# Expert stage of the routed feed-forward: bias handling, PSUM use of the down projection per chunk, gather/scatter order, and placement of expert 0 and 1 work among the token look-ups

A Trainium2 kernel in raw Bass, reviewed for correctness before it was run.

## The reference

~~~python
import numpy as np
import jax
import jax.numpy as jnp
def _softmax(x, axis=-1):
    return jax.nn.softmax(x, axis=axis)
def _gelu(x):
    return jax.nn.gelu(x, approximate=True)
def _silu(x):
    return jax.nn.silu(x)
def _sigmoid(x):
    return jax.nn.sigmoid(x)
def _layernorm(x, axis=-1, eps=1e-05):
    m = jnp.mean(x, axis=axis, keepdims=True)
    v = jnp.var(x, axis=axis, keepdims=True)
    return (x - m) / jnp.sqrt(v + eps)
def _scatter_add(tgt, idx, src, axis=0):
    return tgt.at[idx].add(src)
def _segment_sum(src, seg, n):
    return jax.ops.segment_sum(src, seg, n)
kernel_name = 'mk_metaformer_d1_conv_nhwc512_r4_4f874f'
def setup_inputs(seed: int=0):
    np.random.seed(seed)
    _w = jnp.asarray
    def _rec_inputs():
        import jax
        import jax.numpy as jnp
        _gk = jax.random.key(seed)
        x = -0.0003929 + 0.9999 * jax.random.normal(jax.random.fold_in(_gk, 1), (8, 16, 16, 128), jnp.float32)
        return x
    x = _rec_inputs()
    def _L0_conv_setup():
        import jax, jax.numpy as jnp
        import numpy as np
        HEADS = 8
        DIM_HEAD = 16
        LN_EPS = 1e-05
        def _layernorm(x, gamma, beta):
            mu = jnp.mean(x, axis=-1, keepdims=True)
            var = jnp.mean(jnp.square(x - mu), axis=-1, keepdims=True)
            return (x - mu) * jax.lax.rsqrt(var + LN_EPS) * gamma + beta
        key = jax.random.key(seed)
        k1, k2 = jax.random.split(key)
        B, L, W, C = (8, 16, 16, 128)
        inner = HEADS * DIM_HEAD
        x = jax.random.normal(k1, (B, L, W, C), dtype=jnp.float32)
        w_qkv = jax.random.normal(k2, (C, 3 * inner), dtype=jnp.float32) * 0.02
        q_gamma = jnp.ones((DIM_HEAD,), dtype=jnp.float32)
        q_beta = jnp.zeros((DIM_HEAD,), dtype=jnp.float32)
        k_gamma = jnp.ones((DIM_HEAD,), dtype=jnp.float32)
        k_beta = jnp.zeros((DIM_HEAD,), dtype=jnp.float32)
        return {'x': x, 'w_qkv': w_qkv, 'q_gamma': q_gamma, 'q_beta': q_beta, 'k_gamma': k_gamma, 'k_beta': k_beta}
    _L0_conv_all = _L0_conv_setup()
    _L0_conv_in = {k: v for k, v in _L0_conv_all.items() if k in ('w_qkv', 'q_gamma', 'q_beta', 'k_gamma', 'k_beta')}
    del _L0_conv_all
    def _L0_ffn_setup():
        import jax, jax.numpy as jnp
        import numpy as np
        DIM = 128
        NE = 8
        TOPK = 2
        CF = 1.2
        HID = 4 * DIM
        B, S = (8, 1024)
        key = jax.random.key(seed)
        ks = jax.random.split(key, 4)
        s = 0.02
        return {'x': jax.random.normal(ks[0], (B, S, DIM), jnp.float32), 'gate_w': jax.random.normal(ks[1], (NE, DIM), jnp.float32) * s, 'gate_b': jnp.zeros((NE,), jnp.float32), 'w1': jax.random.normal(ks[2], (NE, DIM, HID), jnp.float32) * s, 'b1': jnp.zeros((NE, HID), jnp.float32), 'w2': jax.random.normal(ks[3], (NE, HID, DIM), jnp.float32) * s, 'b2': jnp.zeros((NE, DIM), jnp.float32)}
    _L0_ffn_all = _L0_ffn_setup()
    _L0_ffn_in = {k: v for k, v in _L0_ffn_all.items() if k in ('gate_w', 'gate_b', 'w1', 'b1', 'w2', 'b2')}
    del _L0_ffn_all
    return {'x': x, 'L0_conv_w_qkv': _L0_conv_in['w_qkv'], 'L0_conv_q_gamma': _L0_conv_in['q_gamma'], 'L0_conv_q_beta': _L0_conv_in['q_beta'], 'L0_conv_k_gamma': _L0_conv_in['k_gamma'], 'L0_conv_k_beta': _L0_conv_in['k_beta'], 'L0_ffn_gate_w': _L0_ffn_in['gate_w'], 'L0_ffn_gate_b': _L0_ffn_in['gate_b'], 'L0_ffn_w1': _L0_ffn_in['w1'], 'L0_ffn_b1': _L0_ffn_in['b1'], 'L0_ffn_w2': _L0_ffn_in['w2'], 'L0_ffn_b2': _L0_ffn_in['b2']}
def reference(x, L0_conv_w_qkv, L0_conv_q_gamma, L0_conv_q_beta, L0_conv_k_gamma, L0_conv_k_beta, L0_ffn_gate_w, L0_ffn_gate_b, L0_ffn_w1, L0_ffn_b1, L0_ffn_w2, L0_ffn_b2):
    import jax
    import jax.numpy as jnp
    def _L0_conv_ref(x, w_qkv, q_gamma, q_beta, k_gamma, k_beta):
        import jax, jax.numpy as jnp
        import numpy as np
        HEADS = 8
        DIM_HEAD = 16
        LN_EPS = 1e-05
        def _layernorm(x, gamma, beta):
            mu = jnp.mean(x, axis=-1, keepdims=True)
            var = jnp.mean(jnp.square(x - mu), axis=-1, keepdims=True)
            return (x - mu) * jax.lax.rsqrt(var + LN_EPS) * gamma + beta
        B, L, W, C = x.shape
        n = L * W
        xf = x.reshape(B, n, C)
        qkv = xf @ w_qkv
        q, k, v = jnp.split(qkv, 3, axis=-1)
        def to_heads(t):
            return t.reshape(B, n, HEADS, DIM_HEAD).transpose(0, 2, 1, 3)
        q, k, v = (to_heads(q), to_heads(k), to_heads(v))
        q = _layernorm(q, q_gamma, q_beta)
        k = _layernorm(k, k_gamma, k_beta)
        dots = jnp.einsum('bhnd,bhne->bhde', k, v)
        out = jnp.einsum('bhnd,bhde->bhne', q, dots) * (1.0 / n)
        out = out.transpose(0, 2, 1, 3).reshape(B, L, W, HEADS * DIM_HEAD)
        return out
    def _L0_ffn_ref(x, gate_w, gate_b, w1, b1, w2, b2):
        import jax, jax.numpy as jnp
        import numpy as np
        DIM = 128
        NE = 8
        TOPK = 2
        CF = 1.2
        HID = 4 * DIM
        B, S = (8, 1024)
        Bq, Sq, D = x.shape
        T = Bq * Sq
        cap = int(CF * T / NE)
        xf = x.reshape(T, D)
        probs = jax.nn.softmax(xf @ gate_w.T + gate_b, axis=-1)
        topw, topi = jax.lax.top_k(probs, TOPK)
        onehot = jax.nn.one_hot(topi, NE, dtype=topw.dtype)
        w_te = jnp.einsum('tk,tke->te', topw, onehot)
        routed = onehot.sum(axis=1) > 0
        wm = jnp.where(routed, w_te, -1.0)
        sel_w, sel_idx = jax.lax.top_k(wm.T, cap)
        sel_w = jnp.maximum(sel_w, 0.0)
        xg = xf[sel_idx]
        h = jax.nn.gelu(jnp.einsum('ecd,edh->ech', xg, w1) + b1[:, None, :], approximate=False)
        out = jnp.einsum('ech,ehd->ecd', h, w2) + b2[:, None, :]
        weighted = out * sel_w[..., None]
        of = jnp.zeros((T, D), x.dtype).at[sel_idx.reshape(-1)].add(weighted.reshape(-1, D))
        return of.reshape(Bq, Sq, D)
    def _gn(v, G=32, eps=1e-05):
        B_, H_, W_, C_ = v.shape
        g = v.reshape(B_, H_, W_, G, C_ // G)
        m = jnp.mean(g, axis=(1, 2, 4), keepdims=True)
        s = jnp.var(g, axis=(1, 2, 4), keepdims=True)
        return ((g - m) / jnp.sqrt(s + eps)).reshape(v.shape)
    def _ln_c(v, eps=1e-06):
        m = jnp.mean(v, axis=-1, keepdims=True)
        s = jnp.var(v, axis=-1, keepdims=True)
        return (v - m) / jnp.sqrt(s + eps)
    def _ln_t(v, eps=1e-05):
        m = jnp.mean(v, axis=-1, keepdims=True)
        s = jnp.var(v, axis=-1, keepdims=True)
        return (v - m) / jnp.sqrt(s + eps)
    def _to_tokens(v):
        B_, H_, W_, C_ = v.shape
        return v.reshape(B_, H_ * W_, C_)
    def _from_tokens(t, like):
        return t.reshape(like.shape)
    x = x + _L0_conv_ref(_ln_c(x), L0_conv_w_qkv, L0_conv_q_gamma, L0_conv_q_beta, L0_conv_k_gamma, L0_conv_k_beta)
    t = _to_tokens(x)
    t = t + _L0_ffn_ref(_ln_t(t), L0_ffn_gate_w, L0_ffn_gate_b, L0_ffn_w1, L0_ffn_b1, L0_ffn_w2, L0_ffn_b2)
    x = _from_tokens(t, x)
    return x
_drawn_inputs = setup_inputs
def setup_inputs(seed=0):
    import zlib
    import numpy as np
    out = dict(_drawn_inputs(seed))
    spreads = {'L0_conv_q_gamma': (1.0, 0.534),
     'L0_conv_q_beta': (0.0, 0.704),
     'L0_conv_k_gamma': (1.0, 0.2),
     'L0_conv_k_beta': (0.0, 0.8),
     'L0_ffn_gate_b': (0.0, 0.8),
     'L0_ffn_b1': (0.0, 0.8),
     'L0_ffn_b2': (0.0, 0.434)}
    factors = {'L0_ffn_gate_w': 2.836, 'L0_ffn_w1': 5.593, 'L0_ffn_w2': 5.106}
    for name, (base, spread) in spreads.items():
        noise = np.random.default_rng([zlib.crc32(name.encode()), seed]).standard_normal(out[name].shape)
        drawn = base * np.exp(spread * noise) if base else spread * noise
        out[name] = jnp.asarray(drawn.astype(out[name].dtype))
    for name, factor in factors.items():
        out[name] = (out[name] * factor).astype(out[name].dtype)
    return out
~~~

## The kernel before

This version passed the check below.

Parts that the change does not touch are left out, as marked.

~~~python
from contextlib import ExitStack
import numpy as np
import concourse.bass as bass
from concourse import mybir
F32 = mybir.dt.float32
F16 = mybir.dt.float16
BF16 = mybir.dt.bfloat16
I32 = mybir.dt.int32
U16 = mybir.dt.uint16
U32 = mybir.dt.uint32
ALU = mybir.AluOpType
ACT = mybir.ActivationFunctionType
AX = mybir.AxisListType.X
P = 128
HEADS, DH = 8, 16
TOPK = 2
CAP_FACTOR = 1.2
LN_C_EPS, LN_H_EPS, LN_T_EPS = 1e-6, 1e-5, 1e-5
UPPER_DIGITS = (3, 3, 4, 4)
LOWER_DIGITS = (3, 3, 3, 3, 4)
def build(nc, x, w_qkv, q_gamma, q_beta, k_gamma, k_beta, gate_w, gate_b, w1, b1, w2, b2, out):
    B, L, W, C = x.shape
    N = L * W
    T = B * N
    E, _, HID = w1.shape
    NT = T // P
    TPB = N // P
    HC = HID // P
    CAP = int(CAP_FACTOR * T / E)
    CHUNKS = [(c * P, min(P, CAP - c * P)) for c in range(-(-CAP // P))]
    NC = len(CHUNKS)
    LAST, HALF = NC - 1, P // 2
    assert CHUNKS[LAST][1] <= HALF and E % 2 == 0
    TE = NT * E
    ROW = C + E
    MAJ = 16
    SUB = P // MAJ
    CM = NC * SUB
    ROUNDS = [(half, sum(ds[i + 1:]), d) for half, ds in enumerate((UPPER_DIGITS, LOWER_DIGITS)) for i, d in enumerate(ds)]
    NR = len(ROUNDS)
    CAND = 2 ** max(d for _, _, d in ROUNDS) - 1
    CUTS = (0, 3 * NT // 8, 3 * NT // 4, NT)
    LEAD = 6
    X_PARTS = [(0, 1), (1, 2), (2, B // 2), (B // 2, B)]
    def part_of(b):
        return next(n for n, (_, end) in enumerate(X_PARTS) if b < end)
    assert C == P and TE == P and HEADS * DH == C
    x_d = x.rearrange("b l w c -> (b l w) c").rearrange("(t p) c -> p t c", p=P)
    out_rows = out.rearrange("b l w c -> (b l w) c")
    out_d = out_rows.rearrange("(t p) c -> p t c", p=P)
    table = nc.dram_tensor("table", [T, ROW], F32, kind="Internal").ap()
    table_d = table.rearrange("(t p) c -> p t c", p=P)
    with ExitStack() as ctx:
        def sb(name, shape, dt=F32):
            return ctx.enter_context(nc.sbuf_tensor(name, shape, dt))
        def sem(name):
            return ctx.enter_context(nc.semaphore(name))
        x_sb = sb("x_sb", [P, NT, C])
        wqkv = sb("wqkv", [C, 3 * C])
        vecs = sb("vecs", [P, 4, DH])
        gate_rows = sb("gate_rows", [E, C])
        gate_bias = sb("gate_bias", [P, E])
        b1_rows = sb("b1_rows", [E * HC, P])
        b2_sb = sb("b2_sb", [P, E, C])
        w1_sb = sb("w1_sb", [C, E, HID])
        w2_sb = sb("w2_sb", [P, E, HC, C])
# ... lines 67 to 147 left out
        fits = sb("fits", [P, E, NT])
        capped = sb("capped", [P, E, NT])
        taken = sb("taken", [P, E, NT])
        pos = sb("pos", [P, E, NT])
        slot = sb("slot", [P, TE], I32)
        maj = sb("maj", [P, TE], I32)
        cm = sb("cm", [P, TE], I32)
        oh_maj = sb("oh_maj", [P, E, NT, MAJ], F16)
        oh_tok = sb("oh_tok", [P, E, NT, MAJ], F16)
        oh_cm = sb("oh_cm", [P, E, NT, CM], F16)
        grid = sb("grid", [MAJ, E, CM], F16)
        index = sb("index", [P, E, NC + 1], U32)
        PAIR_ROWS = 2 * LAST + 1
        xg = kv[:, :, :].rearrange("p t c -> p (t c)")[:, 0:E // 2 * PAIR_ROWS * ROW].rearrange(
            "p (g n r) -> p g n r", g=E // 2, n=PAIR_ROWS)
        gelu_first = sb("gelu_first", [P, 1])
        xgT = sb("xgT", [C, 2, CAP])
        hid = sb("hid", [P, 2, HC, CAP])
        yb = sb("yb", [P, 2, NC, C])
        y = q_work[:, :, :].rearrange("p a t -> p (a t)")[:, 0:E * NC * C].rearrange(
            "p (e n c) -> p e n c", e=E, n=NC)
        banks = [ctx.enter_context(nc.psum_tensor(f"bank{i}", [P, 512], F32)) for i in range(8)]
        ps_T, ps_q, ps_kv, ps_d, ps_o, ps_T1, ps_qss, misc = banks
        ps_logit = misc[:, 0:TE]
        ps_small = misc[:, 256:512]
        ps_run = banks[1][:, 0:2 * TE]
        ps_total = banks[1][:, 2 * TE:2 * TE + E]
        ps_h = [banks[1], banks[2], banks[3], banks[4]]
        ps_x = banks[0]
        ps_ys = [banks[5], banks[7]]
        ps_grid = banks[6]
        ps_cnt = banks[7]
        x_in = [sem(f"x_in{n}") for n in range(len(X_PARTS))]
        wqkv_in, vecs_in, gate_in, b_in, w1_in, w2_in = (sem(n) for n in (
            "wqkv_in", "vecs_in", "gate_in", "b_in", "w1_in", "w2_in"))
        pool_step, dve_step = sem("pool_step"), sem("dve_step")
        ident_ready, const_ready, warm_ready = sem("ident_ready"), sem("const_ready"), sem("warm_ready")
# ... lines 185 to 198 left out
        compared, summed, member_ready, run_done = (
            sem("compared"), sem("summed"), sem("member_ready"), sem("run_done"))
        onehot_ready, grid_done, grid_ready, index_done, index_ready = (
            sem("onehot_ready"), sem("grid_done"), sem("grid_ready"), sem("index_done"), sem("index_ready"))
        pair_gathered = [sem(f"pair_gathered{g}") for g in range(E // 2)]
        gathered = [sem(f"gathered{e}") for e in range(E)]
        xgT_done, xgT_ready, h_done, h_ready, y_done, y_ready = (
            sem("xgT_done"), sem("xgT_ready"), sem("h_done"), sem("h_ready"), sem("y_done"), sem("y_ready"))
        table_out, out_init = sem("table_out"), sem("out_init")
        added = [sem(f"added{e}") for e in range(E)]
        block = ctx.enter_context(nc.Block())
        def img(b):
            return slice(b * TPB, (b + 1) * TPB)
        def cols(b):
            return slice(b * N, (b + 1) * N)
        def xg_chunk(e, c):
            if c < LAST:
                return xg[:, e // 2, e % 2 * LAST + c, :]
            at = e % 2 * HALF
            return xg[at:at + CHUNKS[LAST][1], e // 2, 2 * LAST, :]
        STEPS = B + 5
        def live(b):
            return 0 <= b < B
        @block.sync
        def _(sp):
            for n, (b0, b1_) in enumerate(X_PARTS):
                part = slice(b0 * TPB, b1_ * TPB)
                sp.dma_start(x_sb[:, part, :], x_d[:, part, :]).then_inc(x_in[n], 16)
                if n == 0:
                    sp.dma_start(wqkv[:, :], w_qkv).then_inc(wqkv_in, 16)
                if n == 1:
                    for k, v in enumerate((q_gamma, q_beta, k_gamma, k_beta)):
                        sp.dma_start(vecs[:, k, :], v.partition_broadcast(P)).then_inc(vecs_in, 16)
                    sp.dma_start(gate_rows[:, :], gate_w).then_inc(gate_in, 16)
            sp.dma_start(gate_bias[:, :], gate_b.partition_broadcast(P)).then_inc(gate_in, 16)
            sp.dma_start(b1_rows[:, :], b1.rearrange("e (c p) -> (e c) p", p=P)).then_inc(b_in, 16)
            sp.dma_start(w1_sb[:, :, :], w1.rearrange("e c h -> c e h")).then_inc(w1_in, 16)
            sp.dma_start(w2_sb[:, :, :, :].rearrange("p e c d -> p (e c) d"),
                         w2.rearrange("e (c p) d -> p (e c) d", p=P)).then_inc(w2_in, 16)
            sp.dma_start(b2_sb[:, :, :].rearrange("p e c -> p (e c)"),
                         b2.rearrange("e c -> (e c)").partition_broadcast(P)).then_inc(b_in, 16)
            for b in range(B):
                sp.wait_ge(x1_ready, b + 1)
                sp.dma_start(out_d[:, img(b), :], x1[:, img(b), :]).then_inc(out_init, 16)
            sp.wait_ge(x2_ready, NT)
            sp.wait_ge(routed_ready, 1)
            sp.dma_start(table_d, rows[:, :, :]).then_inc(table_out, 16)
            sp.wait_ge(out_init, 16 * B)
            sp.wait_ge(table_out, 16)
            for e in range(E):
                sp.wait_ge(added[e], 16 * NC)
        @block.gpsimd
        def _(pool):
# ... lines 252 to 268 left out
            link(pool.affine_select(out=hm, in_=hm, compare_op=ALU.is_ge, fill=0.0, base=DH - 1,
                                    pattern=[[DH, HEADS], [0, DH]], channel_multiplier=-1))
            pool.tensor_scalar(head_mean[:, :], head_mask[:, :], 1.0 / N, None, ALU.mult).then_inc(const_ready, 1)
            def late_constants():
                link(pool.memset(upto[:, :], 0.0))
# ... lines 274 to 288 left out
            def scale_k(b):
                def by_head(a):
                    return a.rearrange("p t (h d) -> p t h d", d=DH)
                pool.wait_ge(kv_copied, 4 * b + 2)
                pool.wait_ge(kqrstd_ready, b + 1)
                if b == 0:
                    pool.wait_ge(vec_ready, 1)
                link(pool.tensor_tensor(by_head(kn[:, img(b), :]), by_head(kv[:, img(b), 0:C]),
                                        kq_rstd[:, img(b), 0, :].unsqueeze(3).broadcast_to([P, TPB, HEADS, DH]), ALU.mult))
                pool.tensor_tensor(kn[:, img(b), :], kn[:, img(b), :],
                                   vec_rows[:, 2, :, :].rearrange("p h d -> p (h d)").unsqueeze(1).broadcast_to([P, TPB, C]),
                                   ALU.mult).then_inc(kn_ready, 1)
            def residual(b):
                pool.wait_ge(o_used, b + 1)
                pool.tensor_tensor(x1[:, img(b), :], att[:, img(b), :], xb[:, img(b), :], ALU.add).then_inc(x1_ready, 1)
            for s in range(STEPS):
                if live(s - 3):
                    residual(s - 3)
                if live(s - 1):
                    scale_k(s - 1)
            late_constants()
            def gather(e):
                pool.wait_ge(index_ready, e + 1)
                if e == 0:
                    pool.wait_ge(table_out, 16)
                for c in range(LAST):
                    pool.indirect_dma_start(
                        out=xg_chunk(e, c), out_offset=None, in_=table,
                        in_offset=bass.IndirectOffsetOnAxis(ap=index[:, e, c:c + 1], axis=0)).then_inc(gathered[e], 16)
                if e % 2 == 0:
                    n = HALF + CHUNKS[LAST][1]
                    pool.wait_ge(index_ready, e + 2)
                    pool.indirect_dma_start(
                        out=xg[0:n, e // 2, 2 * LAST, :], out_offset=None, in_=table,
                        in_offset=bass.IndirectOffsetOnAxis(ap=index[0:n, e + 1, NC:NC + 1], axis=0)
                    ).then_inc(pair_gathered[e // 2], 16)
            def scatter(e):
                if e == 0:
                    pool.wait_ge(out_init, 16 * B)
                else:
                    pool.wait_ge(added[e - 1], 16 * NC)
                pool.wait_ge(y_ready, e + 1)
                for c, (_, n) in enumerate(CHUNKS):
                    pool.indirect_dma_start(
                        out=out_rows, out_offset=bass.IndirectOffsetOnAxis(ap=index[0:n, e, c:c + 1], axis=0),
                        in_=y[0:n, e, c, :], in_offset=None, compute_op=ALU.add).then_inc(added[e], 16)
            for e in range(LEAD):
                gather(e)
            for e in range(E):
                if e + LEAD < E:
                    gather(e + LEAD)
                scatter(e)
        @block.scalar
        def _(act):
            def copy_xT(b):
                act.wait_ge(T_done, b + 1)
                act.activation(xT[:, cols(b)], ps_T[:, 0:N], ACT.Copy).then_inc(T_copied, 1)
            def token_std(b):
                act.wait_ge(var_ready, b + 1)
                act.activation(std[:, img(b)], mv[:, img(b), 1], ACT.Sqrt, bias=eps[:, 0:1]).then_inc(std_ready, 1)
            act.wait_ge(const_ready, 1)
            token_std(0)
            copy_xT(0)
            for s in range(STEPS):
                if live(s + 1):
                    copy_xT(s + 1)
                if live(s - 1):
                    act.wait_ge(kqvar_ready, s)
                    act.activation(kq_std[:, img(s - 1), :, :], kq_var[:, img(s - 1), :, :], ACT.Sqrt,
                                   bias=zero1[:, :]).then_inc(kqstd_ready, 1)
                if live(s):
                    act.wait_ge(q_done, s + 1)
                    act.activation(qsqT[:, cols(s)], ps_q[:, 0:N], ACT.Square).then_inc(q_copied, 1)
                    act.activation(qT[:, cols(s)], ps_q[:, 0:N], ACT.Copy).then_inc(q_copied, 1)
                    src = ps_kv[:, :].rearrange("p (t c) -> p t c", t=TPB)
                    act.wait_ge(kv_done, s + 1)
                    act.activation(ksq[:, img(s), :], src[:, :, 0:C], ACT.Square).then_inc(kv_copied, 1)
                    act.activation(kv[:, img(s), 0:C], src[:, :, 0:C], ACT.Copy).then_inc(kv_copied, 1)
                    act.wait_ge(rstd_ready, s + 1)
                    for i in range(TPB):
                        t = s * TPB + i
                        act.activation(kv[:, t, C:2 * C], src[:, i, C:2 * C], ACT.Copy,
                                       scale=rstd[:, t:t + 1]).then_inc(kv_copied, 1)
                if live(s + 1):
                    token_std(s + 1)
                if live(s - 4):
                    act.wait_ge(T1_done, s - 3)
                    act.activation(x1T[:, cols(s - 4)], ps_T1[:, 0:N], ACT.Copy).then_inc(T1_copied, 1)
            act.wait_ge(var2_ready, 1)
            act.activation(std2[:, :], mv2[:, :, 1], ACT.Sqrt, bias=eps[:, 1:2]).then_inc(std2_ready, 1)
            act.wait_ge(shifted_ready, 1)
            act.activation(expd[:, :, :], shifted[:, :, :], ACT.Exp).then_inc(exp_ready, 1)
            act.wait_ge(shift2_ready, 1)
            for t in range(NT):
                act.activation(rows[:, t, 0:C], x1[:, t, :], ACT.Identity, bias=shift2[:, t:t + 1],
                               scale=rstd2[:, t:t + 1]).then_inc(x2_ready, 1)
            def tokens_in(e):
                act.wait_ge(xgT_done, e + 1)
                act.activation(xgT[:, e % 2, :], ps_x[:, 0:CAP], ACT.Copy).then_inc(xgT_ready, 1)
            act.activation(gelu_first[:, :], eps[:, 0:1], ACT.Gelu)
            tokens_in(0)
            for e in range(E):
                if e == 1:
                    tokens_in(1)
                for c in range(HC):
                    act.wait_ge(h_done, HC * e + c + 1)
                    if e >= 2 and c == 0:
                        act.wait_ge(y_done, e - 1)
                    act.activation(hid[:, e % 2, c, :], ps_h[c][:, 0:CAP], ACT.Gelu,
                                   bias=b1T[:, e * HC + c:e * HC + c + 1]).then_inc(h_ready, 1)
        @block.vector
        def _(dve):
            steps = [0]
            def link(ins):
                steps[0] += 1
                ins.then_inc(dve_step, 1)
                dve.wait_ge(dve_step, steps[0])
            def stats(b):
                dve.wait_ge(x_in[part_of(b)], 16)
                for t in range(b * TPB, (b + 1) * TPB):
                    ins = dve.bn_stats(stat[:, t, :], x_sb[:, t, :])
                link(ins)
                for t in range(b * TPB, (b + 1) * TPB):
                    ins = dve.bn_aggr(mv[:, t, :], stat[:, t, :])
                ins.then_inc(var_ready, 1)
            def stats_rest(b):
                dve.wait_ge(var_ready, b + 1)
                dve.tensor_scalar(eps_var[:, img(b)], mv[:, img(b), 1], LN_C_EPS, LN_H_EPS, ALU.add, ALU.mult)
                dve.wait_ge(std_ready, b + 1)
                dve.reciprocal(rstd[:, img(b)], std[:, img(b)]).then_inc(rstd_ready, 1)
# ... lines 419 to 421 left out
            dve.tensor_copy(w_h[:, 2 * C:3 * C], wqkv[:, 2 * C:3 * C])
            link(dve.tensor_reduce(w_sum[:, :], wv, AX, ALU.add))
            dve.scalar_tensor_tensor(w_h[:, 0:2 * C].rearrange("p (h d) -> p h d", d=DH),
                                     w_sum[:, :].unsqueeze(2).broadcast_to([C, 2 * HEADS, DH]), -1.0 / DH, wv,
                                     ALU.mult, ALU.add).then_inc(wh_ready, 1)
            dve.memset(zero1[:, :], 0.0)
            stats_rest(0)
# ... lines 429 to 431 left out
            for k in range(4):
                ins = dve.tensor_copy(vec_rows[:, k, :, :], vecs[:, k, :].unsqueeze(1).broadcast_to([P, HEADS, DH]))
            ins.then_inc(vec_ready, 1)
            dve.wait_ge(gate_in, 32)
            link(dve.tensor_reduce(gate_sum[:, :], gate_rows[:, :], AX, ALU.add))
            dve.scalar_tensor_tensor(gate_c[:, :], gate_sum[:, :].broadcast_to([E, C]), -1.0 / C, gate_rows[:, :],
                                     ALU.mult, ALU.add).then_inc(gatec_ready, 1)
            for s in range(STEPS):
                if live(s - 1):
                    b = s - 1
                    token_part = eps_var[:, img(b)].unsqueeze(2).broadcast_to([P, TPB, HEADS])
                    dve.wait_ge(kv_copied, 4 * b + 1)
                    link(dve.tensor_reduce(kss[:, img(b), :], ksq[:, img(b), :].rearrange("p t (h d) -> p t h d", d=DH),
                                           AX, ALU.add))
                    dve.scalar_tensor_tensor(kq_var[:, img(b), 0, :], kss[:, img(b), :], 1.0 / DH, token_part,
                                             ALU.mult, ALU.add)
                    dve.wait_ge(qss_done, b + 1)
                    dve.scalar_tensor_tensor(kq_var[:, img(b), 1, :],
                                             ps_qss[:, 0:TPB * HEADS].rearrange("p (t h) -> p t h", h=HEADS), 1.0 / DH,
                                             token_part, ALU.mult, ALU.add).then_inc(kqvar_ready, 1)
                if s == 1:
                    dve.wait_ge(small_T, 1)
                    dve.tensor_scalar(head_mean_q[:, :], head_mean[:, :], ps_small[:, 0:1], None, ALU.mult)
                    dve.tensor_copy(gateT[:, :], ps_small[:, 8:8 + E])
                    dve.tensor_copy(qbeta_mat[:, :], ps_small[:, 128:256]).then_inc(small_ready, 1)
                if live(s - 3):
# ... lines 458 to 463 left out
                    dve.tensor_tensor(xb[:, img(b), :], x_sb[:, img(b), :],
                                      ps_o[:, TPB * P:TPB * P + P].unsqueeze(1).broadcast_to([P, TPB, P]),
                                      ALU.add).then_inc(o_used, 1)
                if live(s - 1):
                    dve.wait_ge(kqstd_ready, s)
                    dve.reciprocal(kq_rstd[:, img(s - 1), :, :], kq_std[:, img(s - 1), :, :]).then_inc(kqrstd_ready, 1)
                if live(s - 2):
# ... lines 471 to 474 left out
                    dve.tensor_tensor(dots_b[:, b, :], ps_d[:, 0:P], head_mean[:, :], ALU.mult)
                    dve.tensor_tensor(dots_q[:, b, :], ps_d[:, 0:P], head_mean_q[:, :], ALU.mult).then_inc(dots_ready, 1)
                if live(s + 1):
                    stats(s + 1)
# ... lines 479 to 499 left out
            dve.tensor_tensor(shifted[:, :, :], logit[:, :, :], per_tile(s1), ALU.subtract).then_inc(shifted_ready, 1)
            dve.scalar_tensor_tensor(shift2[:, :], mv2[:, :, 0], -1.0, rstd2[:, :], ALU.mult, ALU.mult).then_inc(shift2_ready, 1)
            dve.wait_ge(const_ready, 2)
            dve.wait_ge(exp_ready, 1)
# ... lines 504 to 522 left out
            for r, (half, shift, d) in enumerate(ROUNDS):
# ... lines 524 to 537 left out
                for t0, t1 in zip(CUTS, CUTS[1:]):
                    dve.tensor_tensor(hits[:, r % 2, 0:n, t0:t1, :],
                                      source[:, t0:t1, :].unsqueeze(1).broadcast_to([P, n, t1 - t0, E]),
                                      cand[:, r % 2, 0:n, :].unsqueeze(2).broadcast_to([P, n, t1 - t0, E]),
                                      ALU.is_ge).then_inc(compared, 1)
                if r == 0:
# ... lines 544 to 550 left out
                link(dve.scalar_tensor_tensor(best[:, r + half, 1:1 + n, :],
                                              ps_cnt[:, 0:n * E].rearrange("p (n e) -> p n e", e=E), CAP - 0.5,
                                              cand[:, r % 2, 0:n, :], ALU.is_ge, ALU.mult))
                link(dve.tensor_reduce(best[:, r + half + 1, 0, :], best[:, r + half, 0:1 + n, :].rearrange("p n e -> p e n"),
                                       AX, ALU.max))
            link(dve.tensor_copy(thr_lower[:, :], best[:, NR + 1, 0, :]))
            link(dve.tensor_tensor(thr[:, :], thr_lower[:, :], thr_upper[:, :], ALU.bitwise_or))
            weight = g3[:, :, :].rearrange("p t e -> p e t")
            threshold = thr[:, :].bitcast(F32).unsqueeze(2).broadcast_to([P, E, NT])
            dve.tensor_tensor(member[:, 0], weight, threshold, ALU.is_gt)
            link(dve.tensor_tensor(member[:, 1], weight, threshold, ALU.is_equal))
            dve.tensor_tensor_scan(members[:, :, :, :].rearrange("p k e t -> p (k e t)"),
                                   tile_run[:, :, :, :].rearrange("p k e t -> p (k e t)"),
                                   member[:, :, :, :].rearrange("p k e t -> p (k e t)"), 0.0,
                                   ALU.mult, ALU.add).then_inc(member_ready, 1)
            dve.wait_ge(run_done, 1)
            run = ps_run.rearrange("p (k e t) -> p k e t", k=2, e=E)
            places = need[:, :].unsqueeze(2).broadcast_to([P, E, NT])
            link(dve.tensor_scalar(need[:, :], ps_total, -1.0, float(CAP), ALU.mult, ALU.add))
            dve.tensor_tensor(fits[:, :, :], run[:, 1], places, ALU.is_le)
            link(dve.tensor_tensor(capped[:, :, :], run[:, 1], places, ALU.min))
            dve.tensor_tensor(fits[:, :, :], fits[:, :, :], member[:, 1], ALU.mult)
            link(dve.tensor_tensor(pos[:, :, :], capped[:, :, :], run[:, 0], ALU.add))
            link(dve.tensor_tensor(taken[:, :, :], fits[:, :, :], member[:, 0], ALU.add))
            link(dve.tensor_tensor(pos[:, :, :], pos[:, :, :], taken[:, :, :], ALU.mult))
            link(dve.tensor_scalar(slot[:, :], pos[:, :, :].rearrange("p e t -> p (e t)"), 1.0, None, ALU.subtract))
            dve.tensor_scalar(maj[:, :], slot[:, :], MAJ - 1, None, ALU.bitwise_and)
            link(dve.tensor_scalar(cm[:, :], slot[:, :], MAJ.bit_length() - 1, None, ALU.logical_shift_right))
            def col(a, e, n):
                return a[:, e * NT:(e + 1) * NT].unsqueeze(2).broadcast_to([P, NT, n])
            def onehot_cm(e):
                dve.tensor_tensor(oh_cm[:, e], col(cm, e, CM), iota_cm[:, :].unsqueeze(1).broadcast_to([P, NT, CM]),
                                  ALU.is_equal)
            def onehot_maj(e):
                link(dve.tensor_tensor(oh_maj[:, e], col(maj, e, MAJ),
                                       iota_maj[:, :].unsqueeze(1).broadcast_to([P, NT, MAJ]), ALU.is_equal))
            def onehot_tok(e):
                dve.tensor_tensor(oh_tok[:, e], oh_maj[:, e], token_id[:, :].unsqueeze(2).broadcast_to([P, NT, MAJ]),
                                  ALU.mult).then_inc(onehot_ready, 1)
            def copy_grid(e):
                dve.wait_ge(grid_done, e + 1)
                dve.tensor_copy(grid[:, e, :], ps_grid[0:MAJ, 0:CM]).then_inc(grid_ready, 1)
            def copy_index(e):
                dve.wait_ge(index_done, e + 1)
                n = NC + e % 2
                dve.tensor_copy(index[:, e, 0:n], ps_grid[:, 64:64 + n]).then_inc(index_ready, 1)
            def tokens_in(e):
                dve.wait_ge(xgT_done, e + 1)
                if e >= 2:
                    dve.wait_ge(h_done, HC * (e - 1))
                dve.tensor_copy(xgT[:, e % 2, :], ps_x[:, 0:CAP]).then_inc(xgT_ready, 1)
            def tokens_out(e):
                dve.wait_ge(y_done, e + 1)
                at, last = e % 2 * HALF, CHUNKS[LAST][1]
                tail = slice(at, at + last)
                mine = slice(e % 2 * LAST, (e % 2 + 1) * LAST)
                ps_y = ps_ys[e % 2]
                dve.tensor_tensor(yb[:, e % 2, 0:LAST, :], ps_y[:, 0:LAST * C].rearrange("p (n c) -> p n c", c=C),
                                  b2_sb[:, e, :].unsqueeze(1).broadcast_to([P, LAST, C]), ALU.add)
                link(dve.tensor_tensor(yb[tail, e % 2, LAST, :], ps_y[tail, LAST * C:(LAST + 1) * C],
                                       b2_sb[tail, e, :], ALU.add))
                dve.tensor_tensor(y[:, e, 0:LAST, :], yb[:, e % 2, 0:LAST, :],
                                  xg[:, e // 2, mine, C + e:C + e + 1].broadcast_to([P, LAST, C]), ALU.mult)
                dve.tensor_scalar(y[0:last, e, LAST, :], yb[tail, e % 2, LAST, :], xg[tail, e // 2, 2 * LAST, C + e:C + e + 1],
                                  None, ALU.mult).then_inc(y_ready, 1)
            onehot_cm(0)
            onehot_maj(0)
            onehot_tok(0)
            for e in range(E):
                if e + 1 < E:
                    onehot_cm(e + 1)
                    onehot_maj(e + 1)
                copy_grid(e)
                if e + 1 < E:
                    onehot_tok(e + 1)
                copy_index(e)
            dve.wait_ge(b_in, 32)
            for e in range(E):
                if e == 1:
                    tokens_in(2)
                if e >= 1 and e + 2 < E:
                    tokens_in(e + 2)
                tokens_out(e)
        @block.tensor
        def _(pe):
            vr = vec_rows[:, :, :, :].rearrange("p k h d -> p k (h d)")
            def keep_warm(bank, times, width=512):
                for _ in range(times):
                    pe.matmul(bank[:, 0:width], warm_rhs[:, 0:P], warm_rhs[:, 0:width], start=True, stop=True)
            def transpose_x(b):
                pe.wait_ge(x_in[part_of(b)], 16)
                if b == 0:
                    pe.wait_ge(ident_ready, 1)
                else:
                    pe.wait_ge(T_copied, b)
                for i in range(TPB):
                    ins = pe.transpose(ps_T[:, i * P:(i + 1) * P], x_sb[:, b * TPB + i, :], ident[:, :])
                ins.then_inc(T_done, 1)
            def project(b):
                pe.wait_ge(T_copied, b + 1)
                if b == 0:
                    pe.wait_ge(wc_ready, 1)
                else:
                    pe.wait_ge(q_copied, 2 * b)
                pe.matmul(ps_q[:, 0:N], w_c[:, 0:C], xT[:, cols(b)], start=True, stop=True).then_inc(q_done, 1)
# ... lines 656 to 662 left out
            def sum_q(b):
                pe.wait_ge(q_copied, 2 * b + 1)
                if b == 0:
                    pe.wait_ge(const_ready, 1)
                else:
                    pe.wait_ge(kqvar_ready, b)
                for i in range(TPB):
# ... lines 670 to 713 left out
            for s in range(STEPS):
# ... lines 715 to 736 left out
                if live(s - 5):
                    gate(s - 5)
            pe.wait_ge(b_in, 32)
            pe.transpose(ps_T[:, 0:E * HC], b1_rows[:, :], ident[0:E * HC, 0:E * HC]).then_inc(b1T_done, 1)
            keep_warm(ps_kv, 20)
            pe.wait_ge(const_ready, 2)
            for r, (_, _, d) in enumerate(ROUNDS):
                n = 2 ** d - 1
                for part, (t0, t1) in enumerate(zip(CUTS, CUTS[1:])):
                    pe.wait_ge(compared, (len(CUTS) - 1) * r + part + 1)
                    for t in range(t0, t1):
                        ins = pe.matmul(ps_cnt[:, 0:n * E], ones16[:, :], hits[:, r % 2, 0:n, t, :],
# ... lines 749 to 755 left out
            keep_warm(ps_kv, 4, 2 * P)
            def find_tokens(e):
                pe.wait_ge(onehot_ready, e + 1)
                if e >= 1:
                    pe.wait_ge(index_ready, e)
                for t in range(NT):
                    ins = pe.matmul(ps_grid[0:MAJ, 0:CM], oh_tok[:, e, t, :], oh_cm[:, e, t, :],
                                    start=(t == 0), stop=(t == NT - 1))
                ins.then_inc(grid_done, 1)
            def spread_tokens(e):
                pe.wait_ge(grid_ready, e + 1)
                by_chunk = grid[:, e, :].rearrange("a (c b) -> a c b", b=SUB)
                for b in range(SUB):
                    ins = pe.matmul(ps_grid[:, 64:64 + NC], spread[:, b, :], by_chunk[:, :, b],
                                    start=(b == 0), stop=(b == SUB - 1))
                half = slice(e % 2 * HALF, (e % 2 + 1) * HALF)
                for b in range(SUB // 2):
                    ins = pe.matmul(ps_grid[half, 64 + NC:64 + NC + 1], spread[:, b, 0:HALF], by_chunk[:, LAST:NC, b],
                                    start=(b == 0), stop=(b == SUB // 2 - 1))
                ins.then_inc(index_done, 1)
            def tokens_in(e):
                pe.wait_ge(gathered[e], 16 * LAST)
                pe.wait_ge(pair_gathered[e // 2], 16)
                if e >= 1:
                    pe.wait_ge(xgT_ready, e)
                for c, (at, n) in enumerate(CHUNKS):
                    rows_at = e % 2 * HALF if c == LAST else 0
                    own = slice(rows_at, rows_at + n)
                    ins = pe.transpose(ps_x[:, at:at + n], xg_chunk(e, c)[:, 0:C], ident[own, own])
                ins.then_inc(xgT_done, 1)
            def up_chunk(e, c):
                if e >= 1:
                    pe.wait_ge(h_ready, HC * (e - 1) + c + 1)
                pe.matmul(ps_h[c][:, 0:CAP], w1_sb[:, e, c * P:(c + 1) * P], xgT[:, e % 2, :],
                          start=True, stop=True).then_inc(h_done, 1)
            def up(e):
                pe.wait_ge(xgT_ready, e + 1)
                for c in range(HC):
                    up_chunk(e, c)
            def down_chunk(e, k):
                if k == 0:
                    pe.wait_ge(h_ready, HC * (e + 1))
                    if e >= 2:
                        pe.wait_ge(y_ready, e - 1)
                at, n = CHUNKS[k]
                y_at = e % 2 * HALF if k == LAST else 0
                for c in range(HC):
                    ins = pe.matmul(ps_ys[e % 2][y_at:y_at + n, k * C:(k + 1) * C], hid[:, e % 2, c, at:at + n],
                                    w2_sb[:, e, c, :], start=(c == 0), stop=(c == HC - 1))
                if k == NC - 1:
                    ins.then_inc(y_done, 1)
            def down(e):
                for k in range(NC):
                    down_chunk(e, k)
            def look_up(e0, e1):
                for e in range(e0, e1):
                    find_tokens(e)
                    keep_warm(ps_kv, 2)
                    spread_tokens(e)
                    keep_warm(ps_kv, 2)
            early = E // 2
            look_up(0, early)
            tokens_in(0)
            pe.wait_ge(w1_in, 16)
            pe.wait_ge(w2_in, 16)
            pe.wait_ge(xgT_ready, 1)
            find_tokens(early)
            up_chunk(0, 0)
            up_chunk(0, 1)
            spread_tokens(early)
            find_tokens(early + 1)
            up_chunk(0, 2)
            up_chunk(0, 3)
            spread_tokens(early + 1)
            tokens_in(1)
            find_tokens(early + 2)
            down_chunk(0, 0)
            down_chunk(0, 1)
            spread_tokens(early + 2)
            find_tokens(early + 3)
            down_chunk(0, 2)
            spread_tokens(early + 3)
            up(1)
            tokens_in(2)
            for e in range(1, E):
                if e + 1 < E:
                    up(e + 1)
                if e + 2 < E:
                    tokens_in(e + 2)
                down(e)
_INS = ['x', 'L0_conv_w_qkv', 'L0_conv_q_gamma', 'L0_conv_q_beta', 'L0_conv_k_gamma', 'L0_conv_k_beta',
        'L0_ffn_gate_w', 'L0_ffn_gate_b', 'L0_ffn_w1', 'L0_ffn_b1', 'L0_ffn_w2', 'L0_ffn_b2']
def kernel(**inputs):
    import numpy as _np
    import concourse.bacc as _bacc
    from concourse import mybir as _mybir
    from concourse.bass_utils import run_bass_kernel_spmd as _run
    nc = _bacc.Bacc("TRN2", target_bir_lowering=False, num_devices=1)
    arrays, args = {}, []
    for name in _INS:
        a = _np.ascontiguousarray(inputs[name])
        arrays[f"in_{name}_dram"] = a
        args.append(nc.dram_tensor(f"in_{name}_dram", a.shape, _mybir.dt.from_np(a.dtype), kind="ExternalInput").ap())
    shape = inputs['x'].shape
    out = nc.dram_tensor("out_0_dram", shape, _mybir.dt.float32, kind="ExternalOutput").ap()
# ... lines 861 to 864 left out
~~~

## The change

The change lets expert work start earlier and flow in smaller pieces. The second bias is multiplied by each token's routing weight ahead of time into `wb2`, so each chunk of the down projection leaves PSUM with one `scalar_tensor_tensor`. The two output banks alternate per chunk rather than per expert, with `y_done` and `y_ready` counting chunks, and each scatter starts as soon as its own chunk is ready. The Pool queue issues 13 gathers first and slots the other seven between scatters, while TensorE and VectorE finish expert 0 before the last two look-ups.

~~~diff
--- before.py
+++ after.py
@@ -39,9 +39,9 @@
     ROUNDS = [(half, sum(ds[i + 1:]), d) for half, ds in enumerate((UPPER_DIGITS, LOWER_DIGITS)) for i, d in enumerate(ds)]
     NR = len(ROUNDS)
     CAND = 2 ** max(d for _, _, d in ROUNDS) - 1
     CUTS = (0, 3 * NT // 8, 3 * NT // 4, NT)
-    LEAD = 6
+    GATHERS_AFTER = (13, 2, 2, 3,)
     X_PARTS = [(0, 1), (1, 2), (2, B // 2), (B // 2, B)]
     def part_of(b):
         return next(n for n, (_, end) in enumerate(X_PARTS) if b < end)
     assert C == P and TE == P and HEADS * DH == C
@@ -162,9 +162,9 @@
             "p (g n r) -> p g n r", g=E // 2, n=PAIR_ROWS)
         gelu_first = sb("gelu_first", [P, 1])
         xgT = sb("xgT", [C, 2, CAP])
         hid = sb("hid", [P, 2, HC, CAP])
-        yb = sb("yb", [P, 2, NC, C])
+        wb2 = sb("wb2", [P, 2, NC, C])
         y = q_work[:, :, :].rearrange("p a t -> p (a t)")[:, 0:E * NC * C].rearrange(
             "p (e n c) -> p e n c", e=E, n=NC)
         banks = [ctx.enter_context(nc.psum_tensor(f"bank{i}", [P, 512], F32)) for i in range(8)]
         ps_T, ps_q, ps_kv, ps_d, ps_o, ps_T1, ps_qss, misc = banks
@@ -306,39 +306,43 @@
                     residual(s - 3)
                 if live(s - 1):
                     scale_k(s - 1)
             late_constants()
-            def gather(e):
+            def gather(e, c):
                 pool.wait_ge(index_ready, e + 1)
-                if e == 0:
-                    pool.wait_ge(table_out, 16)
-                for c in range(LAST):
+                if c < LAST:
                     pool.indirect_dma_start(
                         out=xg_chunk(e, c), out_offset=None, in_=table,
                         in_offset=bass.IndirectOffsetOnAxis(ap=index[:, e, c:c + 1], axis=0)).then_inc(gathered[e], 16)
-                if e % 2 == 0:
+                else:
                     n = HALF + CHUNKS[LAST][1]
-                    pool.wait_ge(index_ready, e + 2)
                     pool.indirect_dma_start(
                         out=xg[0:n, e // 2, 2 * LAST, :], out_offset=None, in_=table,
-                        in_offset=bass.IndirectOffsetOnAxis(ap=index[0:n, e + 1, NC:NC + 1], axis=0)
+                        in_offset=bass.IndirectOffsetOnAxis(ap=index[0:n, e, NC:NC + 1], axis=0)
                     ).then_inc(pair_gathered[e // 2], 16)
             def scatter(e):
                 if e == 0:
                     pool.wait_ge(out_init, 16 * B)
                 else:
                     pool.wait_ge(added[e - 1], 16 * NC)
-                pool.wait_ge(y_ready, e + 1)
                 for c, (_, n) in enumerate(CHUNKS):
+                    pool.wait_ge(y_ready, NC * e + c + 1)
                     pool.indirect_dma_start(
                         out=out_rows, out_offset=bass.IndirectOffsetOnAxis(ap=index[0:n, e, c:c + 1], axis=0),
                         in_=y[0:n, e, c, :], in_offset=None, compute_op=ALU.add).then_inc(added[e], 16)
-            for e in range(LEAD):
-                gather(e)
-            for e in range(E):
-                if e + LEAD < E:
-                    gather(e + LEAD)
-                scatter(e)
+            pool.wait_ge(table_out, 16)
+            order = []
+            for e in range(0, E, 2):
+                order += [(e, c) for c in range(LAST)] + [(e + 1, LAST)] + [(e + 1, c) for c in range(LAST)]
+            assert sum(GATHERS_AFTER) == len(order)
+            done = 0
+            for e in range(-1, E):
+                if e >= 0:
+                    scatter(e)
+                n = GATHERS_AFTER[e + 1] if e + 1 < len(GATHERS_AFTER) else 0
+                for next_e, c in order[done:done + n]:
+                    gather(next_e, c)
+                done += n
         @block.scalar
         def _(act):
             def copy_xT(b):
                 act.wait_ge(T_done, b + 1)
@@ -392,9 +396,9 @@
                     tokens_in(1)
                 for c in range(HC):
                     act.wait_ge(h_done, HC * e + c + 1)
                     if e >= 2 and c == 0:
-                        act.wait_ge(y_done, e - 1)
+                        act.wait_ge(y_done, NC * (e - 1))
                     act.activation(hid[:, e % 2, c, :], ps_h[c][:, 0:CAP], ACT.Gelu,
                                    bias=b1T[:, e * HC + c:e * HC + c + 1]).then_inc(h_ready, 1)
         @block.vector
         def _(dve):
@@ -598,22 +602,27 @@
                 dve.wait_ge(xgT_done, e + 1)
                 if e >= 2:
                     dve.wait_ge(h_done, HC * (e - 1))
                 dve.tensor_copy(xgT[:, e % 2, :], ps_x[:, 0:CAP]).then_inc(xgT_ready, 1)
-            def tokens_out(e):
-                dve.wait_ge(y_done, e + 1)
+            def weigh_bias(e):
                 at, last = e % 2 * HALF, CHUNKS[LAST][1]
                 tail = slice(at, at + last)
                 mine = slice(e % 2 * LAST, (e % 2 + 1) * LAST)
-                ps_y = ps_ys[e % 2]
-                dve.tensor_tensor(yb[:, e % 2, 0:LAST, :], ps_y[:, 0:LAST * C].rearrange("p (n c) -> p n c", c=C),
-                                  b2_sb[:, e, :].unsqueeze(1).broadcast_to([P, LAST, C]), ALU.add)
-                link(dve.tensor_tensor(yb[tail, e % 2, LAST, :], ps_y[tail, LAST * C:(LAST + 1) * C],
-                                       b2_sb[tail, e, :], ALU.add))
-                dve.tensor_tensor(y[:, e, 0:LAST, :], yb[:, e % 2, 0:LAST, :],
+                dve.wait_ge(xgT_done, e + 1)
+                if e >= 2:
+                    dve.wait_ge(y_ready, NC * (e - 1))
+                dve.tensor_tensor(wb2[:, e % 2, 0:LAST, :], b2_sb[:, e, :].unsqueeze(1).broadcast_to([P, LAST, C]),
                                   xg[:, e // 2, mine, C + e:C + e + 1].broadcast_to([P, LAST, C]), ALU.mult)
-                dve.tensor_scalar(y[0:last, e, LAST, :], yb[tail, e % 2, LAST, :], xg[tail, e // 2, 2 * LAST, C + e:C + e + 1],
-                                  None, ALU.mult).then_inc(y_ready, 1)
+                link(dve.tensor_scalar(wb2[tail, e % 2, LAST, :], b2_sb[tail, e, :], xg[tail, e // 2, 2 * LAST, C + e:C + e + 1],
+                                       None, ALU.mult))
+            def tokens_out(e):
+                for c, (_, n) in enumerate(CHUNKS):
+                    at = e % 2 * HALF if c == LAST else 0
+                    own = slice(at, at + n)
+                    dve.wait_ge(y_done, NC * e + c + 1)
+                    dve.scalar_tensor_tensor(y[0:n, e, c, :], ps_ys[(NC * e + c) % 2][own, 0:C],
+                                             xg_chunk(e, c)[:, C + e:C + e + 1], wb2[own, e % 2, c, :],
+                                             ALU.mult, ALU.add).then_inc(y_ready, 1)
             onehot_cm(0)
             onehot_maj(0)
             onehot_tok(0)
             for e in range(E):
@@ -623,15 +632,21 @@
                 copy_grid(e)
                 if e + 1 < E:
                     onehot_tok(e + 1)
                 copy_index(e)
-            dve.wait_ge(b_in, 32)
-            for e in range(E):
-                if e == 1:
-                    tokens_in(2)
-                if e >= 1 and e + 2 < E:
+                if e == E - 3:
+                    dve.wait_ge(b_in, 32)
+                    weigh_bias(0)
+                    tokens_out(0)
+            weigh_bias(1)
+            tokens_in(2)
+            weigh_bias(2)
+            for e in range(1, E):
+                if e + 2 < E:
                     tokens_in(e + 2)
                 tokens_out(e)
+                if e + 2 < E:
+                    weigh_bias(e + 2)
         @block.tensor
         def _(pe):
             vr = vec_rows[:, :, :, :].rearrange("p k h d -> p k (h d)")
             def keep_warm(bank, times, width=512):
@@ -794,17 +809,16 @@
                     up_chunk(e, c)
             def down_chunk(e, k):
                 if k == 0:
                     pe.wait_ge(h_ready, HC * (e + 1))
-                    if e >= 2:
-                        pe.wait_ge(y_ready, e - 1)
+                if NC * e + k >= 2:
+                    pe.wait_ge(y_ready, NC * e + k - 1)
                 at, n = CHUNKS[k]
                 y_at = e % 2 * HALF if k == LAST else 0
                 for c in range(HC):
-                    ins = pe.matmul(ps_ys[e % 2][y_at:y_at + n, k * C:(k + 1) * C], hid[:, e % 2, c, at:at + n],
+                    ins = pe.matmul(ps_ys[(NC * e + k) % 2][y_at:y_at + n, 0:C], hid[:, e % 2, c, at:at + n],
                                     w2_sb[:, e, c, :], start=(c == 0), stop=(c == HC - 1))
-                if k == NC - 1:
-                    ins.then_inc(y_done, 1)
+                ins.then_inc(y_done, 1)
             def down(e):
                 for k in range(NC):
                     down_chunk(e, k)
             def look_up(e0, e1):
@@ -818,25 +832,27 @@
             tokens_in(0)
             pe.wait_ge(w1_in, 16)
             pe.wait_ge(w2_in, 16)
             pe.wait_ge(xgT_ready, 1)
-            find_tokens(early)
             up_chunk(0, 0)
             up_chunk(0, 1)
+            find_tokens(early)
+            up_chunk(0, 2)
             spread_tokens(early)
+            up_chunk(0, 3)
             find_tokens(early + 1)
-            up_chunk(0, 2)
-            up_chunk(0, 3)
+            tokens_in(1)
             spread_tokens(early + 1)
-            tokens_in(1)
+            down(0)
             find_tokens(early + 2)
-            down_chunk(0, 0)
-            down_chunk(0, 1)
+            pe.wait_ge(xgT_ready, 2)
+            up_chunk(1, 0)
+            up_chunk(1, 1)
             spread_tokens(early + 2)
             find_tokens(early + 3)
-            down_chunk(0, 2)
+            up_chunk(1, 2)
+            up_chunk(1, 3)
             spread_tokens(early + 3)
-            up(1)
             tokens_in(2)
             for e in range(1, E):
                 if e + 1 < E:
                     up(e + 1)
~~~

## The check

The check is the build for the chip, then a run in the instruction-level simulator with its race detector on. The run must end, and the outputs must be finite and agree with the reference within bounds. The ways it can end:

A. it passes
B. a data race: two accesses to the same memory (SBUF, PSUM or DRAM) that nothing orders, a PSUM bank conflict among them
C. a semaphore race: a wait that different increments can meet, or an increment or clear that is not ordered with a wait and can change what the wait sees
D. deadlock or hang: instructions wait on each other for ever, whether the build finds the cycle, the simulator stops, or the run times out
E. NaN or inf turns up in an output or on the way
F. wrong values: finite, but they differ from the reference by more than the check allows
G. a read of memory that was never written or still holds another tile's data, or an access out of bounds
H. the build refuses the kernel: no space, an operand or instruction that the hardware rules do not allow, or a check of the builder such as low-precision accumulation
I. the chip stops the program with an error

## The review, before the run

Sizes: T=2048, E=8, NT=16, HC=4, CAP=307, chunks of 128, 128 and 51 rows, NC=3, LAST=2, HALF=64.

**Output banks (5 and 7).** Chunk m = 3e+k goes to `ps_ys[(NC * e + k) % 2]`. The previous user of that bank is m-2, whose evacuation raises `y_ready` to m-1. PE waits `pe.wait_ge(y_ready, NC * e + k - 1)` for m >= 2, which is exact. DVE waits `y_done >= 3e+c+1` and reads the same bank and the same `own` partitions. Bank 7 is now first written by chunk 1 rather than by expert 1. Its earlier DVE reads as `ps_cnt` all come before `onehot_ready`, which PE has already waited on. Each group opens with `start=(c == 0)`, and only written partitions are read.

**hid reuse.** ACT waits `y_done >= 3(e-1)`: 3 at e=2 and 18 at e=7. That covers every chunk of expert e-2.

**wb2.** It has two slots by e%2. `weigh_bias(e)` waits `y_ready >= 3(e-1)`, so `tokens_out(e-2)` has finished reading. The write ends in `link`, the same pattern the old `yb` used. `xg` is safe to read because `xgT_done >= e+1` follows PE's waits on `gathered[e]` and `pair_gathered`. `b2_sb` is covered by `dve.wait_ge(b_in, 32)`. Calls cover 0, 1, 2, then 3 to 7, once each.

**Deadlock, the place that deserves the least trust.** DVE now stops inside the index loop at e=5 for `tokens_out(0)`.
- It needs `y_done` 1 to 3 from `down(0)`. PE reaches that after `spread_tokens(5)`, which needs `grid_ready` 6, given earlier in the same DVE trip.
- `down_chunk(0,2)` needs `y_ready` 1. DVE supplies it after chunk 0, with `index_done` 6 already posted.
- `find_tokens(6)` needs `onehot_ready` 7 and `index_ready` 6, both issued before DVE stops.
- `tokens_in(1)` on PE needs `gathered[1]`, whose indices are ready at 2.
- `up_chunk(1,0)` needs `xgT_ready` 2 from ACT, which follows the four gelus of expert 0. All four of its up chunks precede `tokens_in(1)` on PE.
- After the loop, DVE's `tokens_in(2)` needs `xgT_done` 3 and `h_done` 4. PE's `up(2)` then gets `xgT_ready` 3 before DVE waits on anything from `down(1)`.

**Pool.** `order` has 4×5 = 20 entries and 13+2+2+3 = 20.
- The first 13 end at (5, LAST), needing `index_ready` 6, which is posted before DVE stops.
- Expert 5's gathers follow scatter 0 and PE needs them in trip 3. Expert 6's follow scatter 1, and the last pair's tail follows scatter 2. PE needs those in trip 4, after `down(2)`. There is no cycle.
- The tail gather still reads column NC of the odd expert's index after `index_ready >= e+1`. No new writer touches bank 6 between the even and odd look-ups, so rows 0 to 63 of that column survive as before.

**Scatter.** `y_ready >= 3e+c+1` matches the chunk. `added[e]` still totals 48, and the next expert waits for it. By scatter 6, Pool has already waited for `index_ready` 8. `y` has a separate region per expert and chunk. Writing it earlier overlaps only look-ups 6 and 7, whose one-hot tiles and grid are separate allocations.

**xgT and ps_x.** DVE's `h_done >= 4(e-1)` and PE's `xgT_ready >= e` are unchanged. `up_chunk(1,c)` waits `h_ready >= c+1`, so ps_h banks are drained. ACT's and DVE's `xgT_ready` increments are chained through `xgT_done`.

**Operands.** For an odd tail, the PSUM input, weight and `wb2` all start at partition 64 while the output starts at 0. The old `tensor_scalar` had the same shift. There is one PSUM input, and the two SBUF operands share a quadrant. The skill's page "VectorE: DVE Perf Modes" makes mismatched SBUF starts the hazard, and there are none. `wb2` is as large as `yb` was.

**Numerics.** ps·w + b2·w equals (ps+b2)·w up to fp32 rounding. All gathered rows used, 128 or 51, are written.

What remains is lines not shown that might mention the renamed buffer or the recounted semaphores, which is unlikely.

A 0.93, B 0.02, C 0.01, D 0.015, E 0.002, F 0.01, G 0.003, H 0.008, I 0.002

Forecast: A

## The result

The version passed the check.

## An earlier try

An earlier version of this change failed with a data race:

~~~text
RaceCondition: Single-core race (core 0)
WRITE(wb2) without proper synchronization with prior op READ(wb2) which is DVE instruction #312, but this WRITE is only synchronized with DVE instructions through #311.
Prior Instruction I-1144 : DVE TensorScalarPtr wait:S[y_done]>=5 out=[dt.float32@q_work_set+512:[[4096, 128], [1, 128]]] in=[dt.float32@bank5_set:[[512, 128], [1, 128]], dt.float32@kv_set+537:[[4096, 128], [1, 1]], dt.float32@wb2_set+512:[[768, 128], [1, 128]]] op0=AluOpType.mult reverse0=False op1=AluOpType.add reverse1=False apply_transpose=False is_tensor_scalar_addr=False is_scalar_tensor_tensor=True is_tensor_tensor_scan=False negate_second_output=False  update:S[y_ready]++1
Current Instruction I-1148 : DVE TensorTensor wait:S[xgT_done]>=4 out=[dt.float32@wb2_set+384:[[768, 128], [1, 256]]] in=[dt.float32@b2_sb_set+384:[[1024, 128], [0, 2], [1, 128]], dt.float32@kv_set+1083:[[4096, 128], [136, 2], [0, 128]]] op=AluOpType.mult 
~~~

From that version to this one:

~~~diff
--- before.py
+++ after.py
@@ -602,18 +602,20 @@
                 dve.wait_ge(xgT_done, e + 1)
                 if e >= 2:
                     dve.wait_ge(h_done, HC * (e - 1))
                 dve.tensor_copy(xgT[:, e % 2, :], ps_x[:, 0:CAP]).then_inc(xgT_ready, 1)
             def weigh_bias(e):
                 at, last = e % 2 * HALF, CHUNKS[LAST][1]
                 tail = slice(at, at + last)
                 mine = slice(e % 2 * LAST, (e % 2 + 1) * LAST)
                 dve.wait_ge(xgT_done, e + 1)
+                if e >= 2:
+                    dve.wait_ge(y_ready, NC * (e - 1))
                 dve.tensor_tensor(wb2[:, e % 2, 0:LAST, :], b2_sb[:, e, :].unsqueeze(1).broadcast_to([P, LAST, C]),
                                   xg[:, e // 2, mine, C + e:C + e + 1].broadcast_to([P, LAST, C]), ALU.mult)
                 link(dve.tensor_scalar(wb2[tail, e % 2, LAST, :], b2_sb[tail, e, :], xg[tail, e // 2, 2 * LAST, C + e:C + e + 1],
                                        None, ALU.mult))
             def tokens_out(e):
                 for c, (_, n) in enumerate(CHUNKS):
                     at = e % 2 * HALF if c == LAST else 0
                     own = slice(at, at + n)
                     dve.wait_ge(y_done, NC * e + c + 1)
~~~

## Which parts matter

Each of these was run through the same check:

- the change without its part at lines 798 to 838 (from `if e >= 2:`) of the kernel before: deadlocked ("DeadlockException: Deadlock detected! / simulate(): machine quiescent with 38 timeline(s) still parked — deadlock: /   core 0 I-1110: parked on SemWait { wait: SyncWait { sync_type: semaphore, id: 177, ant_name: Some("y_done"), wait_mode: sem_ge_imm, wait_value: Some(1), wait_reg: None }, receive_overhead_ns: 7 }")

## Why

**`wb2`, where the earlier try failed.** `wb2` has two slots, chosen by `e % 2`. `weigh_bias(e)` writes a slot that `tokens_out(e-2)` reads, and both run on VectorE.

The race report can be counted out. The write starts at `wb2_set+384`, slot 1, and reads `b2_sb_set+384`, so it is `weigh_bias(3)`. The earlier read at `wb2_set+512` waits for `y_done` 5 = 3·1+1+1, so it is `tokens_out(1)` on chunk 1.

That try had only the wait on `xgT_done`, and TensorE posts `xgT_done` 4 in `tokens_in(3)`, before `down(1)`. The "#311" in the report fits the chunk-0 instruction just before. Chunk 2 waits for `y_done` 6, and TensorE posts that only after its own wait for `y_ready` 4, which proves chunk 0 finished. Nothing proved chunk 1.

The added line `dve.wait_ge(y_ready, NC * (e - 1))` asks for 6 at e = 3, which includes chunks 0, 1 and 2 of expert 1. VectorE raises `y_ready` itself. By each such call it has issued exactly 3(e-1) increments, so the wait covers everything and cannot starve. A value one lower would leave out the chunk-2 reader (not run).

In the earlier try the detector stopped at e = 3, not at e = 2. Before `weigh_bias(2)` the code has the `link` at the end of `weigh_bias(1)`, which comes after `tokens_out(0)`. That probably ordered e = 2 already, but no run isolates it.

**VectorE stopping inside the look-up loop.** After `copy_index(5)` VectorE runs `tokens_out(0)` and does not reach `copy_grid(6)` until expert 0 is evacuated. So TensorE must finish `down(0)` before anything that needs `grid_ready` 7. The new order does: `spread_tokens(early + 1)`, then `down(0)`, and only later `spread_tokens(early + 2)`.

The run without the TensorE part, which brings back the old order and the old `down_chunk`, deadlocks. The parked wait that the message prints is `y_done` at value 1. In the new VectorE and ScalarE code only `tokens_out(0)` on chunk 0 waits for 1, since ScalarE's lowest value is 3.

In the old TensorE order, `spread_tokens(early + 2)` comes before `down_chunk(0, 2)`, and the old code raises `y_done` only in that last chunk. By the code, TensorE waits in `spread_tokens(6)` for `grid_ready` 7. VectorE would post it in trip 6 and stands in trip 5 waiting for `y_done` 1. Each holds what the other needs.

The removed part contains both the reorder and the per-chunk `y_done`, so the run does not separate them. By reading, bringing back either one alone would still hang: the old order at `y_done` 3, the old `down_chunk` with its own waits at `y_done` 2 (neither run). Moving the early work from `e == E - 3` to one trip sooner should hang as well, because `spread_tokens(5)` precedes `down(0)` (not run).

**Output banks.** Chunk m = 3e+k uses bank m % 2. `pe.wait_ge(y_ready, NC * e + k - 1)` admits it only after chunk m-2 has been read. VectorE's `y_done` wait of m+1 holds its read until the matmul group has ended.

**`hid`.** `act.wait_ge(y_done, NC * (e - 1))` was rescaled to chunks. Left at `e - 1`, that wait would ask for only one chunk of expert 0 before the Gelu of expert 2 writes `hid` slot 0. By the code the `h_done` wait would still order the two, because TensorE runs `up(2)` after `down(0)` (not run).

**Gathers and scatters.** `GATHERS_AFTER` sums to 20, the length of `order`. The first 13 need at most `index_ready` 6, which VectorE posts before its early stop. Each scatter waits for `NC * e + c + 1`, its own chunk.

**Numbers.** `ps·w + b2·w` regroups `(ps + b2)·w`, and the check accepted the rounding. The evidence does not measure any gain in speed.

## On a chip

The pass says nothing about time on a chip. It leaves open whether silicon needs every same-engine wait that the race detector demanded; the Trainium skill's page "VectorE: DVE Perf Modes" says that a Vector instruction can read stale data from the one just before it without a semaphore, which supports keeping such waits; the race on `wb2` is a write after a read, which that measurement does not cover. By the code, no new Vector instruction takes two SBUF inputs from different quadrants, the form that page ties to hangs.

## The review in hindsight

The forecast was right. Two steps decided it. For the bias buffer the review wrote "`weigh_bias(e)` waits `y_ready >= 3(e-1)`, so `tokens_out(e-2)` has finished reading", and the earlier try shows that this very wait separates a race from a pass.

For the early stop it named "Deadlock, the place that deserves the least trust" and placed `down(0)` after `spread_tokens(5)`, with `find_tokens(6)` needing only signals already posted. The run without the TensorE part hangs at `y_done` 1, so the suspicion was aimed at the right place and closed by the right order.

One real gap: the review never wrote down that `spread_tokens(6)` needs `grid_ready` 7, which VectorE posts only after its stop. That is the edge that makes the placement of `down(0)` necessary, not merely possible.

## What to carry to other kernels

When a buffer is written and read by the same engine in alternating slots, do not count on program order to release the slot, which the race detector here did not accept: look for a wait whose value covers the last reader, since a chain through another engine may cover only the earlier ones. When one engine is made to stop in the middle of a loop that feeds another, list every signal it posts after the stop and check that the other engine needs none of them before posting what the stop waits for. When a semaphore changes from counting experts to counting chunks, rescale every waiter and check the order of both engines together.
